# A change to a kernel

A Trainium2 kernel in raw Bass. Each change is traced through the code before it is run; then its result is given, and at the end why.

## The inputs

The reference program's inputs, by name, type and shape:

~~~text
x: float32 [1024, 512]
src: int32 [17408]
dst: int32 [17408]
L0_gnn_W: float32 [512, 512]
L0_gnn_b: float32 [512]
L0_gnn_diffusion_weights: float32 [4]
L0_ffn_Wg: float32 [512, 64]
L0_ffn_bg: float32 [64]
L0_ffn_W1: float32 [64, 512, 256]
L0_ffn_b1: float32 [64, 256]
L0_ffn_W2: float32 [64, 256, 512]
L0_ffn_b2: float32 [64, 512]
L0_ffn_gamma: float32 [512]
L0_ffn_beta: float32 [512]
L1_gnn_W1: float32 [512, 1024]
L1_gnn_att_src1: float32 [8, 128]
L1_gnn_att_dst1: float32 [8, 128]
L1_gnn_b1: float32 [1024]
L1_gnn_W2: float32 [1024, 512]
L1_gnn_att_src2: float32 [8, 64]
L1_gnn_att_dst2: float32 [8, 64]
L1_gnn_b2: float32 [512]
L1_ffn_Wr: float32 [512, 8]
L1_ffn_br: float32 [8]
L1_ffn_W1: float32 [8, 512, 256]
L1_ffn_b1: float32 [8, 256]
L1_ffn_W2: float32 [8, 256, 512]
L1_ffn_b2: float32 [8, 512]
~~~

## The kernel

This version passes the check below. Parts that the changes do not touch are left out, as marked.

~~~python
from contextlib import ExitStack
import concourse.bass as bass
from concourse import mybir
ALU = mybir.AluOpType
ACT = mybir.ActivationFunctionType
F32 = mybir.dt.float32
F32R = mybir.dt.float32r
BF16 = mybir.dt.bfloat16
F16 = mybir.dt.float16
I32 = mybir.dt.int32
U32 = mybir.dt.uint32
X = mybir.AxisListType.X
RMAX = bass.bass_isa.ReduceOp.max
P = 128
KIB = 1024
# ... lines 16 to 18 left out
def build(nc, ins, out):
    x_d, src_d, dst_d = ins["x"], ins["src"], ins["dst"]
    N, D = x_d.shape
    E = src_d.shape[0]
    NT = N // P
# ... lines 24 to 29 left out
    HEADS, CH1 = ins["L1_gnn_att_src1"].shape
# ... lines 31 to 38 left out
    with ctx:
# ... lines 40 to 49 left out
        def place(name, shape, dt, at):
            return nc.alloc_sbuf_tensor_at(name, shape, dt, offset=BASE + at)
# ... lines 52 to 54 left out
        PS = ctx.enter_context(nc.psum_tensor("PS", [P, 8, 512], F32))
# ... lines 56 to 59 left out
        mask = place("mask", [P, NT, N], BF16, 80 * KIB)
        iota = place("iota", [P, N], F16, 96 * KIB)
        ident = place("ident", [P, P], F32, 98 * KIB)
        onesb = place("onesb", [P, P], BF16, 98 * KIB + 512)
        before = place("before", [P, P], BF16, 98 * KIB + 768)
# ... lines 65 to 84 left out
        def bcast(v, n):
            return v.rearrange("(o n) -> o n", o=1).to_broadcast([P, n])
# ... lines 87 to 92 left out
        def layernorm(name, src, xln, xT, loaded=None, vectors=None):
# ... lines 94 to 96 left out
            with nc.Block() as block:
                @block.vector
                def _(dve):
# ... lines 100 to 119 left out
                    for t in range(NT):
                        dve.tensor_scalar(xln[:, t, :], src[:, t, :], mv[:, t, 0:1], rs[:, t:t + 1],
                                          ALU.subtract, ALU.mult).then_inc(s_tiles, 1)
                @block.scalar
                def _(act):
# ... lines 125 to 129 left out
                    for t in range(NT):
                        act.wait_ge(s_turned, t + 1)
                        act.copy(xT[:, :, t * P:(t + 1) * P],
                                 PS[:, t % 2, :].rearrange("p (k n) -> p k n", k=KD)).then_inc(s_moved, 1)
                @block.tensor
                def _(pe):
# ... lines 136 to 138 left out
                    for t in range(NT):
# ... lines 140 to 142 left out
                        for k in range(KD):
                            last = pe.transpose(PS[:, t % 2, k * P:(k + 1) * P], xln[:, t, k * P:(k + 1) * P],
                                                ident[:])
# ... lines 146 to 170 left out
        both = place("both", [P, 2, N], F32, 176 * KIB)
# ... lines 172 to 186 left out
        with nc.Block() as block:
# ... lines 188 to 196 left out
            def _(pool):
# ... lines 198 to 211 left out
                pool.memset(ident[:], 0.0)
                link(pool.memset(before[:], 1.0))
                pool.affine_select(before[:], before[:], [[1, P]], ALU.is_gt, 0.0, base=0, channel_multiplier=-1)
                pool.affine_select(ident[:], ident[:], [[1, P]], ALU.not_equal, 1.0, base=0,
# ... lines 216 to 218 left out
                def own_edge(t):
                    own = slice(t * P, (t + 1) * P)
                    pool.wait_ge(s_mask, t + 1)
                    link(pool.affine_select(mask[:, t, own], mask[:, t, own], [[1, P]], ALU.not_equal, 0.0, base=0,
# ... lines 223 to 225 left out
                for i in range(NT):
                    own = slice(i * P, (i + 1) * P)
                    pool.wait_ge(s_raw, i + 1)
                    pool.tensor_tensor(both[:, i % 2, own], both[:, i % 2, own], ident[:], ALU.add).then_inc(s_both, 1)
                    link(pool.tensor_tensor(CT[:, i, own], CT[:, i, own], ident[:], ALU.add))
                own_edge(NT - 1)
            @block.vector
            def _(dve):
# ... lines 234 to 264 left out
                link(dve.tensor_tensor(CNT, HI, LO, ALU.subtract))
                link(dve.tensor_tensor_scan(END, CNT, CNT, 0.0, ALU.add, ALU.bypass))
                link(dve.tensor_tensor(BEG, END, CNT, ALU.subtract))
                link(dve.tensor_tensor(DEL, LO, BEG, ALU.subtract))
# ... lines 269 to 286 left out
                def remainder(t):
                    dve.wait_ge(s_hi0, t + 1)
                    dve.tensor_tensor(by_tile(lo_x, t), PS[:, 5, :].rearrange("p (k n) -> p k n", k=KD),
                                      hi_x[:, t, :].bitcast(F32).rearrange("p (k n) -> p k n", k=KD), ALU.subtract
# ... lines 291 to 317 left out
            def _(act):
                def turned_x(t):
                    act.wait_ge(s_xt, t + 1)
                    act.copy(by_tile(xT, t), PS[:, 4, :].rearrange("p (k n) -> p k n", k=KD)).then_inc(s_xtm, 1)
                def turned_C(t):
                    act.wait_ge(s_ctt, t + 1)
                    PC = PS[:, 6:8, :].rearrange("p a (i n) -> p (a i) n", n=P)
                    act.copy(by_tile(CT, t), PC)
# ... lines 326 to 332 left out
                def higher(t):
                    act.wait_ge(s_h0, t + 1)
                    act.copy(hi_x[:, t, :], PS[:, 5, :]).then_inc(s_hi0, 1)
                def masked_out(t):
                    act.activation(mask[:, t, :], PS[:, 2 * (t % 2):2 * (t % 2) + 2, :].rearrange("p a n -> p (a n)"),
# ... lines 338 to 345 left out
                for t in range(NT):
                    act.wait_ge(s_tile, t + 1)
                    act.copy(C[:, t, :], PS[:, 2 * (t % 2):2 * (t % 2) + 2, :].rearrange("p a n -> p (a n)")
# ... lines 349 to 364 left out
            def _(pe):
                pe.wait_ge(s_const, 1)
                pe.wait_ge(s_eflt, 1)
                for a, e in enumerate((srcf, dstf)):
                    for c in range(EC):
                        last = pe.transpose(PS[:, 0, (EC * a + c) * EQ:(EC * a + c + 1) * EQ],
                                            e[:, c * P:(c + 1) * P], ident[0:EQ, 0:EQ])
# ... lines 372 to 375 left out
                def turn_x(t):
# ... lines 377 to 379 left out
                    for k in range(KD):
                        mm = pe.transpose(PS[:, 4, k * P:(k + 1) * P], xln[:, t, k * P:(k + 1) * P], ident[:])
                    mm.then_inc(s_xt, 1)
                def turn_C(t):
# ... lines 384 to 386 left out
                    for i in range(NT):
                        mm = pe.transpose(PS[:, 6 + i // 4, (i % 4) * P:(i % 4 + 1) * P], C[:, t, i * P:(i + 1) * P],
                                          ident[:])
# ... lines 390 to 442 left out
        class Vectors:
# ... lines 444 to 457 left out
            def load(self, sp):
# ... lines 459 to 466 left out
                for j, w in enumerate(("L1_gnn_W1", "L1_gnn_W1", "L1_gnn_W2", "L1_gnn_W2")):
                    half = ins[w].rearrange("(g k p) n -> g p k n", g=2, p=P)[j % 2]
                    sp.dma_start(self.wc[:, n * j:n * (j + 1), :].rearrange(
                        "p (k c) n -> p k (c n)", c=half.shape[2] // 512), half).then_inc(self.s_wc[j], 16)
            def clear(self, pool):
                pool.memset(self.att2T[:], 0.0).then_inc(self.s_zero, 1)
            def turn_att(self, pe):
                pe.wait_ge(self.s_att, 64)
                pe.transpose(PS[:, 4, 0:2 * HEADS], self.att1[:], ident[0:2 * HEADS, 0:2 * HEADS])
                pe.transpose(PS[:, 4, 2 * HEADS:3 * HEADS], self.att2[:], ident[0:HEADS, 0:HEADS]
                             ).then_inc(self.s_attp, 1)
            def turned(self, pe, i):
# ... lines 479 to 481 left out
                for b in range(4):
                    mm = pe.transpose(PS[:, 5 + i % 2, b * P:(b + 1) * P], self.wc[:, i, b * P:(b + 1) * P], ident[:])
# ... lines 484 to 505 left out
            def move_att(self, act):
                act.wait_ge(self.s_attp, 1)
                act.wait_ge(self.s_zero, 1)
                act.copy(self.att1T[:], PS[:, 4, 0:2 * HEADS])
                for a in range(2):
                    for half in range(2):
                        own = slice(half * CH2, (half + 1) * CH2)
                        last = act.copy(self.att2T[own, :, 2 * a + half], PS[own, 4, 2 * HEADS + a * HEADS // 2:
                                                                              2 * HEADS + (a + 1) * HEADS // 2])
                last.then_inc(self.s_attm, 1)
            def move(self, act, first, last):
                for i in range(first, last):
# ... lines 518 to 520 left out
                    act.copy(self.wct[:, i % 2, :], PS[:, 5 + i % 2, :]).then_inc(self.s_wtm, 1)
# ... lines 522 to 524 left out
                act.copy(v1[:].rearrange("p k n -> p (k n)"), PS[:, 7, 0:KD * 2 * HEADS])
                act.copy(v2[:].rearrange("p k n -> p (k n)"), PS[:, 7, KD * 2 * HEADS:(KD + KF) * 2 * HEADS])
        vectors = Vectors()
        with nc.Block() as block:
# ... lines 529 to 559 left out
            def _(act):
                for i in range(1, STEPS + 1):
                    for t in range(NT):
# ... lines 563 to 573 left out
                        if i < STEPS:
                            act.copy(hi[(i + 1) % 2][:, t, :], cur[:, n % 2, :]).then_inc(s_hi, 1)
            @block.vector
            def _(dve):
# ... lines 578 to 587 left out
                for i in range(1, STEPS + 1):
                    for t in range(NT):
# ... lines 590 to 604 left out
                        else:
                            dve.wait_ge(s_hi, n + 1)
                            dve.tensor_tensor(lo[(i + 1) % 2][:, t, :], cur[:, n % 2, :],
                                              hi[(i + 1) % 2][:, t, :].bitcast(F32), ALU.subtract).then_inc(s_lo, 1)
# ... lines 609 to 611 left out
        def routing(name, X0, K, logits_w, bias_d, b2_d, flat, NB, xs, xln, xT, sb, prefetch, vectors=None):
# ... lines 613 to 628 left out
            with nc.Block() as block:
# ... lines 630 to 647 left out
                def _(pe):
# ... lines 649 to 669 left out
                    for t in range(NT):
                        mm = pe.transpose(PS[0:X0, t // 4, (t % 4) * P:(t % 4 + 1) * P], sw[:, t, :], ident[:])
                    mm.then_inc(s_tw, 1)
                @block.scalar
                def _(act):
                    if K == 1:
                        act.wait_ge(s_lead, 1)
                        act.activation(sb["gate"][:], sm[:], ACT.Exp).then_inc(s_gate, 1)
                    for t in range(NT if K > 1 else 0):
                        act.wait_ge(s_ready, t + 1)
                        act.activation(lg[:, t, :], lg[:, t, :], ACT.Exp, bias=nm[:, t:t + 1],
# ... lines 681 to 684 left out
                    act.copy(swT[:], PS[0:X0, 0:2, :].rearrange("p a n -> p (a n)")).then_inc(s_twm, 1)
                @block.vector
                def _(dve):
# ... lines 688 to 715 left out
                    last = dve.tensor_tensor(M[:].rearrange("p t k e -> p (t k) e"),
                                             iotaf[:, 0:X0].unsqueeze(1).to_broadcast([P, NT * K, X0]),
                                             idxf[:].rearrange("p t k -> p (t k)").unsqueeze(2).to_broadcast(
# ... lines 719 to 729 left out
                    def over_tokens(v):
                        return v[:].unsqueeze(1).to_broadcast([P, NT, X0])
                    rank = PS[:, 2, 0:NT * X0].rearrange("p (t e) -> p t e", e=X0)
                    if flat:
                        summed(off, cnt)
                        link(dve.tensor_tensor(off[:], off[:], cnt[:], ALU.subtract))
                        link(dve.tensor_tensor(G[:], rank, over_tokens(off), ALU.add))
                    else:
                        link(dve.tensor_scalar(first[:], cnt[:], float(P), None, ALU.min))
                        link(dve.tensor_tensor(more[:], cnt[:], first[:], ALU.subtract))
                        summed(off, first)
                        summed(offo, more)
                        link(dve.tensor_tensor(offo[:], offo[:], more[:], ALU.subtract))
                        link(dve.tensor_scalar(offo[:], offo[:], off[:, X0 - 1:X0], None, ALU.add))
                        link(dve.tensor_tensor(off[:], off[:], first[:], ALU.subtract))
                        link(dve.scalar_tensor_tensor(beg[:], offo[:], float(-P), off[:], ALU.add, ALU.subtract))
# ... lines 746 to 748 left out
                    link(dve.tensor_tensor(MG[:], M[:], G[:].unsqueeze(2).to_broadcast([P, NT, K, X0]), ALU.mult))
# ... lines 750 to 775 left out
                    link(dve.tensor_tensor(beg[:], cum[:], nb[:], ALU.subtract))
# ... lines 777 to 781 left out
                    def over_blocks(v):
                        return v[0:lanes, :].unsqueeze(1).to_broadcast([lanes, NO, X0])
# ... lines 784 to 789 left out
                    link(dve.tensor_tensor(c0[:], c0[:], c1[:], ALU.subtract))
# ... lines 791 to 875 left out
        def wait(eng, s, v):
            if not isinstance(v, int) or v > 0:
                eng.wait_ge(s, v)
# ... lines 879 to 887 left out
        def experts(tag, blocks, table, W1_d, W2_d, b1_d, xs, ys, rows, loop, s_w, fetched, owner=None, picked=None,
# ... lines 889 to 899 left out
            with nc.Block() as block:
                @block.gpsimd
                def _(pool):
# ... lines 903 to 906 left out
                    def fetch(e):
                        wait(pool, s_t, e - 3)
# ... lines 909 to 928 left out
                def _(sp):
# ... lines 930 to 932 left out
                    def body(e, g, j, last):
                        wait(sp, s_y, e - 3)
# ... lines 935 to 949 left out
                def _(pe):
                    pe.wait_ge(s_b1, 16)
                    for c in range(HC):
                        mm = pe.transpose(PS[:, 6, c * NX:(c + 1) * NX], b1s[0:NX, c * P:(c + 1) * P],
                                          ident[0:NX, 0:NX])
                    mm.then_inc(s_b1t, 1)
                    def turn(e, g, j):
                        pe.wait_ge(s_xg[j % 4], (g * (WR // 4) + j // 4 + 1) * 16)
                        wait(pe, s_tm, e - 1)
                        for k in range(KD):
                            mm = pe.transpose(PS[:, j % 2, k * P:(k + 1) * P], xg[:, j % 4, k * P:(k + 1) * P], ident[:])
                        mm.then_inc(s_t, 1)
                    def hidden(e, g, j):
                        pe.wait_ge(s_w[j], (g + 1) * 32)
                        pe.wait_ge(s_tm, e + 1)
                        wait(pe, s_hm, e - 1)
# ... lines 966 to 970 left out
                    def output(e, j):
                        pe.wait_ge(s_hm, e + 1)
                        wait(pe, s_ym, e - 1)
# ... lines 974 to 987 left out
                def _(act):
                    act.wait_ge(s_b1t, 1)
                    act.copy(b1T[:, :, 0:NX], PS[:, 6, 0:HC * NX].rearrange("p (c e) -> p c e", c=HC)).then_inc(s_b1m, 1)
                    act.wait_ge(s_b1m, 1)
                    def body(e, g, j, last):
                        col = expert(act, e)
                        act.wait_ge(s_h, e + 1)
                        wait(act, s_y, e - 1)
# ... lines 996 to 1001 left out
                    def store(e, j):
# ... lines 1003 to 1005 left out
                        wait(act, s_ys[0], 16 * (e + 1))
# ... lines 1007 to 1014 left out
                def _(dve):
                    def turned(e, j):
                        dve.wait_ge(s_t, e + 1)
                        wait(dve, s_h, e - 1)
                        dve.tensor_copy(xgT[:, j % 2, :, :].rearrange("p k n -> p (k n)"), PS[:, j % 2, :]
                                        ).then_inc(s_tm, 1)
                    def moved(e, fours, j):
                        dve.wait_ge(s_y, e + 1)
                        if picked is None:
                            wait(dve, s_ys[0], 16 * (e - 2))
                        else:
                            wait(dve, s_ys[j], 16 * fours)
# ... lines 1027 to 1042 left out
        with nc.Block() as block:
# ... lines 1044 to 1066 left out
            def _(pe):
                def body(j):
                    pe.wait_ge(s_xg, (j + 1) * 16)
                    for k in range(KD):
                        mm = pe.transpose(PS[:, 0, k * P:(k + 1) * P], xg[:, 0, k * P:(k + 1) * P], ident[:])
# ... lines 1072 to 1125 left out
        with nc.Block() as block:
# ... lines 1127 to 1144 left out
            def _(pe):
# ... lines 1146 to 1152 left out
                for t in range(NT):
# ... lines 1154 to 1156 left out
                    for k in range(KD):
                        mm = pe.transpose(PS[:, 3, k * P:(k + 1) * P], xln[:, t, k * P:(k + 1) * P], ident[:])
# ... lines 1159 to 1184 left out
            def _(act):
                def h_moved(t):
                    act.wait_ge(s_h, t + 1)
                    act.copy(h1[:, t, 0:HEADS // 2, 0:CH1],
                             PS[:, 4 + t % 2, :].rearrange("p (h c) -> p h c", c=CH1)).then_inc(s_hm, 1)
                    act.wait_ge(s_hq, t + 1)
                    q = slice(t % 2 * FH1 // 2, (t % 2 + 1) * FH1 // 2)
                    act.copy(h1[:, t, HEADS // 2:HEADS // 2 + 2, 0:CH1],
                             PS[:, 6, q].rearrange("p (h c) -> p h c", c=CH1)).then_inc(s_hqm, 1)
# ... lines 1194 to 1197 left out
                for t in range(NT):
# ... lines 1199 to 1205 left out
                    if t:
                        h_moved(t - 1)
                    act.wait_ge(s_xt, t + 1)
                    act.copy(by_tile(xT, t), PS[:, 3, :].rearrange("p (k n) -> p k n", k=KD)).then_inc(s_xtm, 1)
            @block.vector
            def _(dve):
# ... lines 1212 to 1235 left out
                def added(t):
                    o = o0[:, t % 4, :]
                    if t == 0:
                        dve.wait_ge(s_gb, 16)
                    link(dve.scalar_tensor_tensor(o, o, mv[:, t, 0:1], gamma[:], ALU.subtract, ALU.mult))
                    dve.wait_ge(s_sqrt, t + 1)
                    rooted(one(ve, t), one(sq, t), one(tq, t))
                    link(dve.tensor_scalar(one(tq, t), one(tq, t), 0.5, None, ALU.mult))
                    link(dve.reciprocal(one(rs, t), one(tq, t)))
                    link(dve.scalar_tensor_tensor(x[:, t, :], o, one(rs, t), x[:, t, :], ALU.mult, ALU.add))
                    link(dve.bn_stats(st2[:, t, :], x[:, t, :]))
                    link(dve.bn_aggr(mv2[:, t, :], st2[:, t, :]))
                    dve.tensor_scalar(one(ve2, t), mv2[:, t, 1:2], LN_EPS, None, ALU.add).then_inc(s_stat2, 1)
                def scaled(t):
                    dve.wait_ge(s_sqrt2, t + 1)
                    rooted(one(ve2, t), one(sq2, t), one(tq2, t))
                    link(dve.tensor_scalar(one(tq2, t), one(tq2, t), 0.5, None, ALU.mult))
                    link(dve.reciprocal(one(rs2, t), one(tq2, t)))
                    dve.scalar_tensor_tensor(one(nmr2, t), mv2[:, t, 0:1], -1.0, one(rs2, t), ALU.mult, ALU.mult
                                             ).then_inc(s_rs2, 1)
                summed(0)
                for t in range(NT):
                    added(t)
                    if t + 1 < NT:
                        summed(t + 1)
                    scaled(t)
                dve.wait_ge(s_ab, NT)
                dve.tensor_copy(ab[:].rearrange("p t h -> p (t h)"), PS[:, 7, 0:NT * 2 * HEADS])
        x2T = place("x2T", [P, KF, N], F32, 16 * KIB)
        as02 = place("as02", [P, NT, HEADS], F32, 97 * KIB + 256)
        b1T2 = place("b1T2", [P, HEADS], F32, 97 * KIB + 512)
        dn = place("dn", [P, 12], F32, 97 * KIB + 544)
        rd = place("rd", [P, 12], F32, 97 * KIB + 608)
        spare = place("spare", [P, HEADS], F32, 97 * KIB + 672)
        mrow = place("mrow", [P, 2, NT], F32, 97 * KIB + 704)
        zx = place("zx", [P, NT], F32, 97 * KIB + 768)
        zy = place("zy", [P, NT], F32, 97 * KIB + 864)
        q4 = place("q4", [P, 2, NT], F32, 97 * KIB + 800)
        RING = 4
        PR = 4
# ... lines 1276 to 1281 stand in the diff
        PT = place("PT", [P, PR, N], F32, 161 * KIB)
        adb = place("adb", [P, 2, N], F32, 185 * KIB)
        qb = place("qb", [P, 2, N], F32, 193 * KIB)
        o1 = place("o1", [P, 9, CH1], F32, 201 * KIB)
        def wide(first_bank):
            return PS[:, first_bank:first_bank + 2, :].rearrange("p a n -> p (a n)")
        def attend(tag, KI, CH, xT, W, W_d, v, h, bias_d, adr, qdr, final):
            F = HEADS * CH
            FH = F // 2
            PER = min(512 // (CH + 1), 4)
            NBK = -(-NT // PER)
# ... lines 1293 to 1299 stand in the diff
            if final:
                UNITS = [[(t, 0, slice(0, FH), slice(0, FH))] for t in range(NT)] + quarters
                H0 = 6
                H_AT = (0, 1), (0, 3), (1, 1), (1, 5), (2, 1), (2, 5), (3, 5), (4, 1), (4, 5), (5, 1)
# ... lines 1304 to 1311 stand in the diff
            assert H0 + len(H_AT) == len(UNITS)
            def h_units(hd, s):
                if not final:
                    if hd < HEADS - 2:
                        return 2 if s == NT - 1 else 0
                    return 2 + s // 2 + 1
# ... lines 1318 to 1326 stand in the diff
                if hd == 0:
                    return FIRST[s]
# ... lines 1329 to 1336 stand in the diff
                bias = place(tag + "_bias", [P, F], F32, 16 * KIB)
                zo = place(tag + "_zo", [P, NT, F], F32, 129 * KIB)
                zt = place(tag + "_zt", [P, 2, F], F32, 18 * KIB)
                oT = place(tag + "_oT", [CH + 1, N], F32, 201 * KIB)
            s_ad, s_qb = [sem(f"{tag}_ad{j}") for j in range(2)], [sem(f"{tag}_qb{j}") for j in range(2)]
            s_w = [sem(f"{tag}_w{j}") for j in range(2)]
            s_q0, s_q0m = sem(tag + "_q0"), sem(tag + "_q0_moved")
            s_sel, s_high, s_rest, s_mid, s_last, s_a3 = (
                sem(f"{tag}_{k}") for k in ("sel", "a_high", "a_rest", "a_mid", "a_last", "a_parts"))
            rest = place(tag + "_rest", [2 * HEADS, N], F32, 157 * KIB)
            mid = place(tag + "_mid", [2 * HEADS, N], BF16, 173 * KIB)
            s_a, s_am, s_row, s_b, s_bm, s_h, s_hm, s_ones, s_as, s_max, s_q, s_qc, s_qrow = (
                sem(f"{tag}_{k}") for k in ("a", "am", "row", "b", "bm", "h", "hm", "ones", "as", "max", "q", "qc",
                                            "qrow"))
            s_bias, s_relu, s_sum, s_all, s_exp, s_O, s_ev, s_tr, s_xm, s_chain = (
                sem(f"{tag}_{k}") for k in ("bias", "relu", "sum", "scores", "exp", "O", "ev", "tr", "xm", "chain"))
            s_oT, s_z, s_ze, s_ln = (sem(f"{tag}_{k}") for k in ("oT", "z", "ze", "ln"))
            with nc.Block() as block:
                @block.sync
                def _(sp):
                    for half in range(2 if final else 0):
                        sp.dma_start(W[half][:], W_d.rearrange(
                            "(k p) n -> p k n", p=P)[:, :, half * FH:(half + 1) * FH]).then_inc(s_w[half], 16)
                    if not final:
                        with nc.allow_non_contiguous_dma(reason="one value per head and partition"):
                            sp.dma_start(b1T2[:], bias_d.rearrange("(h c) -> c h", c=CH)).then_inc(s_bias, 16)
                    sp.wait_ge(s_am, 1)
                    sp.dma_start(adr, aTs[:]).then_inc(s_row, 16)
                    sp.wait_ge(s_row, 16)
                    for hd in range(HEADS):
                        if hd >= 2:
                            sp.wait_ge(s_exp, NT * (hd - 1))
                        sp.dma_start(adb[:, hd % 2, :], bcast(adr[HEADS + hd], N)).then_inc(s_ad[hd % 2], 16)
                        if hd:
                            sp.wait_ge(s_q, hd + 1)
                            with nc.allow_non_contiguous_dma(reason="one value per tile and partition"):
                                sp.dma_start(qdr[hd].rearrange("(t p) -> p t", p=P), q4[:, hd % 2, :]
                                             ).then_inc(s_qrow, 16)
                            sp.wait_ge(s_qrow, 16 * hd)
                            sp.dma_start(qb[:, hd % 2, :], bcast(qdr[hd], N)).then_inc(s_qb[hd % 2], 16)
                        if final and hd == HEADS - 1:
# ... lines 1378 to 1380 left out
                def _(pool):
# ... lines 1382 to 1384 left out
                    def q(hd):
                        pool.wait_ge(s_max, NT * hd + NT)
# ... lines 1387 to 1390 left out
                        link(pool.tensor_tensor(zx[:], a_dst, zx[:], ALU.subtract), 4 * hd + 4)
                        wait(pool, s_qrow, 16 * (hd - 2))
# ... lines 1393 to 1395 left out
                    pool.memset(sel[:], 0.0).then_inc(s_sel, 1)
                    pool.wait_ge(s_sel, 1)
                    for at in (0, 32, 64):
                        own = slice(at, at + 2 * HEADS)
                        pool.tensor_copy(sel[own, :], ident[own, own])
                    pool.wait_ge(s_high, 1)
                    pool.tensor_tensor(rest[:], aTs[:], a3[0:2 * HEADS, :], ALU.subtract).then_inc(s_rest, 1)
                    pool.wait_ge(s_mid, 1)
                    pool.tensor_tensor(rest[:], rest[:], mid[:], ALU.subtract).then_inc(s_last, 1)
                    pool.wait_ge(s_bm, 1)
                    q(0)
                    pool.wait_ge(s_a3, 1)
                    for k in range(PAIRS):
                        hd, s = k // NT, k % NT
                        if k == 0:
                            pool.wait_ge(s_q0m, 1)
                        elif s == 0:
                            pool.wait_ge(s_qb[hd % 2], 16 * (hd // 2 + hd % 2))
                        wait(pool, s_exp, k - RING + 1)
                        pool.tensor_tensor(am[:, k % RING, :], CT[:, s, :], qb[:, hd % 2, :], ALU.add
                                           ).then_inc(s_sum, 1)
                        if k in Q_AFTER:
                            q(Q_AFTER[k])
                @block.scalar
                def _(act):
                    def relu(k):
                        hd, s = k // NT, k % NT
                        if s == 0:
                            act.wait_ge(s_ad[hd % 2], 16 * (hd // 2 + 1))
                        wait(act, s_all, k)
                        act.activation(RELU, adb[:, hd % 2, :], ACT.Relu, bias=ab[:, s, hd:hd + 1]
                                       ).then_inc(s_relu, 1)
                    def exp(k):
                        hd, s = k // NT, k % NT
                        act.wait_ge(s_all, k + 1)
                        wait(act, s_O, k - PR + 1)
                        act.activation(PT[:, k % PR, :], am[:, k % RING, :], ACT.Exp, bias=as02[:, s, hd:hd + 1],
                                       scale=1 - NEG_SLOPE).then_inc(s_exp, 1)
                    def moved(hd):
                        act.wait_ge(s_O, NT * hd + NT)
                        wait(act, s_tr, hd)
                        act.copy(oT[:], PS[0:CH + 1, 0:2, :].rearrange("p a n -> p (a n)")).then_inc(s_oT, 1)
                    def out(hd, half):
                        act.wait_ge(s_tr, 2 * hd + half + 1)
                        act.activation(x2T[:, hd, half * 512:(half + 1) * 512], PS[:, 3, :], ACT.Relu,
                                       bias=b1T2[:, hd:hd + 1]).then_inc(s_xm, 1)
                    def h_moved(i, bank):
                        act.wait_ge(s_h, i + 1)
                        t, half, columns_in, _ = UNITS[i][0]
                        tiles, heads = len(UNITS[i]), (columns_in.stop - columns_in.start) // CH
                        first = half * HEADS // 2 + columns_in.start // CH if half < 2 else HEADS - 2
                        act.copy(h[:, t:t + tiles, first:first + heads, 0:CH],
                                 PS[:, bank, 0:tiles * heads * CH].rearrange("p (t h c) -> p t h c", h=heads, c=CH)
                                 ).then_inc(s_hm, 1)
                    act.wait_ge(s_a, 1)
                    act.copy(aTs[:], PS[0:2 * HEADS, 4:6, :].rearrange("p a n -> p (a n)")).then_inc(s_am, 1)
# ... lines 1452 to 1475 stand in the diff
                            relu(k + 1)
                        exp(k)
                        if (hd, s) in H_MOVED:
                            h_moved(H_MOVED[hd, s], 3)
                        if final and s == 0 and hd:
                            moved(hd - 1)
                        if not final and s == 6 and hd:
                            out(hd - 1, 0)
                        if not final and s == 1 and hd >= 2:
                            out(hd - 2, 1)
                    if not final:
                        out(HEADS - 2, 1)
                        out(HEADS - 1, 0)
                        out(HEADS - 1, 1)
                    else:
                        moved(HEADS - 1)
                        for t in range(NT):
                            act.wait_ge(s_z, t + 1)
                            act.activation(zt[:, t % 2, :], zo[:, t, :], ACT.Exp, bias=nmt[:, t:t + 1],
                                           accum_out=sq[:, t:t + 1]).then_inc(s_ze, 1)
                            act.wait_ge(s_ze, t + 1)
                        act.activation(ve[:], sq[:], ACT.Ln).then_inc(s_ln, 1)
                @block.vector
                def _(dve):
                    def link(ins, n, s=s_chain):
                        ins.then_inc(s, 1)
                        dve.wait_ge(s, n)
                    def maxed(hd, t):
                        if t == 0:
                            dve.wait_ge(s_as, hd + 1)
# ... lines 1506 to 1512 stand in the diff
                        dve.wait_ge(s_relu, k + 1)
                        dve.tensor_tensor(am[:, k % RING, :], RELU, am[:, k % RING, :], ALU.add).then_inc(s_all, 1)
                    def normed(hd):
                        if final:
                            dve.wait_ge(s_tr, hd + 1)
                        else:
                            dve.wait_ge(s_O, NT * hd + NT)
                        bank = 2 if final else 0
                        O = PS[:, bank:bank + NBK, 0:PER * (CH + 1)].rearrange("p b (t c) -> p b t c", c=CH + 1)
                        link(dve.tensor_scalar(dn[:, 0:NBK * PER].rearrange("p (b t) -> p b t", t=PER), O[:, :, :, CH],
                                               1e-16, None, ALU.add), 2 * hd + 1)
                        link(dve.reciprocal(rd[:, 0:NBK * PER], dn[:, 0:NBK * PER]), 2 * hd + 2)
                        scale = rd[:, 0:NBK * PER].rearrange("p (b t) -> p b t", t=PER).unsqueeze(3).to_broadcast(
                            [P, NBK, PER, CH])
                        if final:
                            dst = zo[:, :, hd * CH:(hd + 1) * CH]
                        else:
                            wait(dve, s_tr, 2 * hd)
                            dst = o1[:, 0:NBK * PER, :]
                        dst = dst.rearrange("p (b t) c -> p b t c", t=PER)
                        if final:
                            dve.tensor_tensor(dst, O[:, :, :, 0:CH], scale, ALU.mult).then_inc(s_ev, 1)
                        else:
                            for b in range(NBK):
                                dve.tensor_tensor(dst[:, b, :, :], O[:, b, :, 0:CH], scale[:, b, :, :], ALU.mult
                                                  ).then_inc(s_ev, 1)
                    if final:
                        dve.wait_ge(s_b, 1)
                        dve.tensor_copy(ab[:].rearrange("p t h -> p (t h)"), PS[:, 3, 0:NT * 2 * HEADS]
                                        ).then_inc(s_bm, 1)
                        dve.wait_ge(s_bm, 1)
# ... lines 1544 to 1553 stand in the diff
                        if hd and s == (4 if final else 1):
                            normed(hd - 1)
                        for ahead, t in maxima(hd, s):
                            maxed(ahead, t)
                    normed(HEADS - 1)
                    if final:
                        dve.wait_ge(s_ev, HEADS * EVS)
                        dve.wait_ge(s_bias, 16)
                        n = 2 * HEADS
                        for t in range(NT):
                            n += 2
                            link(dve.tensor_tensor(zo[:, t, :], zo[:, t, :], bias[:], ALU.add), n - 1)
                            link(dve.tensor_reduce(dn[:, 0:1], zo[:, t, :], X, ALU.max), n)
                            dve.tensor_scalar(nmt[:, t:t + 1], dn[:, 0:1], -1.0, None, ALU.mult).then_inc(s_z, 1)
                            dve.wait_ge(s_z, t + 1)
                        dve.wait_ge(s_ln, 1)
                        link(dve.tensor_tensor(ve[:], ve[:], nmt[:], ALU.subtract), n + 1)
                        for t in range(NT):
                            last = dve.scalar_tensor_tensor(x[:, t, :], zo[:, t, :], ve[:, t:t + 1], x[:, t, :],
                                                            ALU.subtract, ALU.add)
                        link(last, n + 2)
                @block.tensor
                def _(pe):
                    if final:
                        for half in range(2):
                            for k in range(KI):
                                mm = pe.matmul(PS[0:2 * HEADS, 4 + half, :], v[:, k, :],
                                               xT[:, k, half * 512:(half + 1) * 512],
                                               start=(k == 0), stop=(k == KI - 1))
                        mm.then_inc(s_a, 1)
                        pe.wait_ge(s_am, 1)
                        for t in range(NT):
                            mm = pe.transpose(PS[:, 3, t * 2 * HEADS:(t + 1) * 2 * HEADS], aTs[:, t * P:(t + 1) * P],
                                              ident[0:2 * HEADS, 0:2 * HEADS])
                        mm.then_inc(s_b, 1)
                    else:
                        for t in range(NT):
                            mm = pe.transpose(PS[0:2 * HEADS, 4 + t // 4, (t % 4) * P:(t % 4 + 1) * P], ab[:, t, :],
                                              ident[:])
# ... lines 1593 to 1608 stand in the diff
                        for tile, half, columns_in, columns_out in UNITS[i]:
                            for k in range(KI):
                                mm = pe.matmul(PS[:, bank, columns_out], xT[:, k, tile * P:(tile + 1) * P],
                                               W[half][:, k, columns_in], start=(k == 0), stop=(k == KI - 1))
                        mm.then_inc(s_h, 1)
                    def h_ready(hd, s):
                        wait(pe, s_hm, h_units(hd, s))
                    def gather(hd, s):
                        h_ready(hd, s)
                        pe.wait_ge(s_exp, NT * hd + s + 1)
                        for d in range(NT):
                            if s == 0 and d % PER == 0:
                                wait(pe, s_ev, NBK * (hd - 1) + d // PER + 1)
                            mm = pe.matmul(PS[:, d // PER, (d % PER) * (CH + 1):(d % PER + 1) * (CH + 1)],
                                           PT[:, (NT * hd + s) % PR, d * P:(d + 1) * P], h[:, s, hd, :],
                                           start=(s == 0 and d % PER == 0),
                                           stop=(s == NT - 1 and d in (NT - 1, *range(PER - 1, NT, PER))))
                        mm.then_inc(s_O, 1)
                    def columns(hd, s):
                        if s == 0:
                            wait(pe, s_oT, hd)
                        h_ready(hd, s)
                        pe.wait_ge(s_exp, NT * hd + s + 1)
                        for half in range(2):
                            mm = pe.matmul(PS[0:CH + 1, half, :], h[:, s, hd, :],
                                           PT[:, (NT * hd + s) % PR, half * 512:(half + 1) * 512], start=(s == 0),
                                           stop=(s == NT - 1))
                        mm.then_inc(s_O, 1)
                    def rows(hd, moved):
                        pe.wait_ge(s_oT, hd + 1)
                        wait(pe, s_ev, hd)
                        wait(pe, s_hm, moved)
                        for d in range(NT):
                            mm = pe.transpose(PS[:, 2 + d // PER, (d % PER) * (CH + 1):(d % PER + 1) * (CH + 1)],
                                              oT[:, d * P:(d + 1) * P], ident[0:CH + 1, 0:CH + 1])
                        mm.then_inc(s_tr, 1)
                    def turned(hd, half, moved):
                        pe.wait_ge(s_ev, EVS * (hd + 1))
                        wait(pe, s_xm, 2 * hd + half)
                        pe.wait_ge(s_hm, moved)
                        for d in range(NT // 2):
                            mm = pe.transpose(PS[:, 3, d * P:(d + 1) * P], o1[:, half * NT // 2 + d, :], ident[:])
                        mm.then_inc(s_tr, 1)
                    def q_row(hd):
# ... lines 1653 to 1659 stand in the diff
                    if final:
# ... lines 1661 to 1675 stand in the diff
                        if k in A_ROW:
                            a_row(A_ROW[k])
                        columns(hd, s) if final else gather(hd, s)
                        if (hd, s) in H_AFTER:
                            wait(pe, s_hm, H_AFTER[hd, s])
                            if final:
                                wait(pe, s_ev, hd if s > 2 else hd - 1)
                            else:
                                wait(pe, s_xm, turns)
                            h_tile(H_AFTER[hd, s], 3)
                        if final and s == 2 and hd:
                            rows(hd - 1, h_before(hd, s))
                        if not final and s in (3, 7) and hd:
                            turned(hd - 1, s // 7, h_before(hd, s))
                            turns += 1
                    if final:
                        rows(HEADS - 1, len(UNITS))
                    else:
                        turned(HEADS - 1, 0, len(UNITS))
                        turned(HEADS - 1, 1, len(UNITS))
        phase()
        attend("a1", KD, CH1, xT, W1t, None, v1, h1, ins["L1_gnn_b1"], a_dram[0], q_dram[0], False)
        h2 = place("h2", [P, NT, HEADS, CH2 + 1], F32, 112 * KIB)
        W2t = [place(f"W2t{j}", [P, KF, HEADS * CH2 // 2], F32, at * KIB) for j, at in ((0, 129), (1, 177))]
        phase()
        attend("a2", KF, CH2, x2T, W2t, ins["L1_gnn_W2"], v2, h2, ins["L1_gnn_b2"], a_dram[1], q_dram[1], True)
        xln3 = place("xln3", [P, NT, D], F32, 48 * KIB)
        xT3 = place("xT3", [P, KD, N], F32, 64 * KIB)
        r1 = router_buffers("r1", NX1, 1, NB1, False, 176 * KIB)
        assert NX1 == WR
        def last_experts(sp):
            for e in range(NX1):
                load_weights(sp, ins["L1_ffn_W1"], ins["L1_ffn_W2"], slice(e, e + 1), e, s_w1)
        assert r1["end"] <= ARENA
        phase()
        layernorm("ln3", x, xln3, xT3)
        phase()
        routing("rt1", NX1, 1, ins["L1_ffn_Wr"], ins["L1_ffn_br"], ins["L1_ffn_b2"], False, NB1,
                xs_dram[1], xln3, xT3, r1, last_experts)
# ... lines 1715 to 1767 left out
~~~

## The check

Each version is built for the chip and then run in the instruction-level simulator with its race detector on. The run must end, and the outputs must be finite and agree with the reference within bounds. A version can fail by a data race, a semaphore race, a deadlock, NaN or inf, wrong values, a read of memory that it has not written, or a refusal by the build. The simulator fills memory that was never written with NaN and refuses most reads of bytes that still belong to an earlier tile.

## Change 1, to the kernel above

~~~diff
--- before.py
+++ after.py
@@ -1276,6 +1276,7 @@
         aTs = place("aTs", [2 * HEADS, N], F32, 102 * KIB)
         a3 = place("a3", [P, N], BF16, 110 * KIB)
         sel = place("sel", [P, 2 * HEADS], BF16, 97 * KIB + 896)
+        warm = place("warm", [P, 1], F32, 97 * KIB + 928)
         A3 = 64 + 2 * HEADS
         masked = place("masked", [P, N], F32, 106 * KIB)
         am = place("am", [P, RING, N], F32, 145 * KIB)
@@ -1293,7 +1294,12 @@
             SLOPE = 1 / NEG_SLOPE
             PAIRS = HEADS * NT
             EVS = 1 if final else NBK
-            RELU, ASB = wide(4), wide(6)
+            RELU = wide(4)
+            SECOND = 2 if final else 1
+            def row_bank(hd):
+                return SECOND if hd == 1 else 6
+            def unit_bank(i):
+                return i % 2 if final else (0, 3, 0)[i]
             FQ = FH // 2
             quarters = [[(t + n, 1, slice(q * FQ, (q + 1) * FQ), slice(n * FQ, (n + 1) * FQ)) for n in range(2)]
                         for q in range(2) for t in range(0, NT, 2)]
@@ -1304,8 +1310,8 @@
             else:
                 UNITS = [[(NT - 1, 0, slice(0, FH), slice(0, FH))], [(NT - 1, 1, slice(0, FQ), slice(0, FQ))],
                          *([(t, 2, slice(0, FQ), out) for t, _, _, out in unit] for unit in quarters[NT // 2:])]
-                H0 = 2
-                H_AT = (0, 1), (0, 5), (1, 1), (2, 1)
+                H0 = 3
+                H_AT = (0, 1), (0, 5), (1, 1)
             H_AFTER = dict(zip(H_AT, range(H0, len(UNITS))))
             LATE = 3 if final else 2
             H_MOVED = {(hd + (s + LATE) // NT, (s + LATE) % NT): i for (hd, s), i in H_AFTER.items()}
@@ -1318,9 +1324,7 @@
                 if hd < HEADS // 2:
                     return s + 1
                 return NT + (hd - HEADS // 2) // 2 * (NT // 2) + s // 2 + 1
-            EARLY = 5
-            FIRST = {0: ((1, 5),), 1: ((1, 6),), 2: ((1, 7),), 3: ((2, 0), (2, 1)), 4: ((2, 2), (2, 3)),
-                     5: ((2, 4), (2, 5)), 6: ((2, 6), (2, 7)), 7: ((3, 0),)}
+            FIRST = {**{s: ((2, s),) for s in range(5)}, 5: ((2, 5), (2, 6)), 6: ((2, 7),), 7: ((3, 0),)}
             LATER = ({0: (1,), 1: (2,), 2: (3,), 3: (4,), 5: (5, 6), 6: (7,)} if final else
                      {0: (1,), 2: (2,), 3: (3,), 4: (4, 5), 5: (6,), 6: (7,)})
             def maxima(hd, s):
@@ -1329,8 +1333,8 @@
                 if s == NT - 1:
                     return ((hd + 3, 0),) if hd + 3 < HEADS else ()
                 return tuple((hd + 2, t) for t in LATER.get(s, ())) if hd + 2 < HEADS else ()
-            A_ROW = {1: 2, **{8 * (hd - 3) + 6: hd for hd in range(3, HEADS)}}
-            Q_AFTER = {4: 1, 7: 2, **{NT * (hd - 1) + 2: hd for hd in range(3, HEADS)}}
+            A_ROW = {0: 2, **{8 * (hd - 3) + 6: hd for hd in range(3, HEADS)}}
+            Q_AFTER = {1: 1, **{NT * (hd - 1) + 2: hd for hd in range(2, HEADS)}}
             def h_before(hd, s):
                 return H0 + sum(at < (hd, s) for at in H_AFTER)
             if final:
@@ -1452,24 +1456,26 @@
                     act.wait_ge(s_am, 1)
                     act.wait_ge(s_sel, 1)
                     act.copy(a3[0:2 * HEADS, :], aTs[:]).then_inc(s_high, 1)
-                    h_moved(0, 0)
+                    h_moved(0, unit_bank(0))
                     act.wait_ge(s_rest, 1)
                     act.copy(mid[:], rest[:]).then_inc(s_mid, 1)
-                    h_moved(1, 1)
+                    h_moved(1, unit_bank(1))
                     act.wait_ge(s_mid, 1)
                     act.copy(a3[32:32 + 2 * HEADS, :], mid[:])
                     act.wait_ge(s_last, 1)
                     act.copy(a3[64:64 + 2 * HEADS, :], rest[:]).then_inc(s_a3, 1)
+                    act.activation(warm[:], ident[:, 0:1], ACT.Exp)
                     for i in range(2, H0 - 2):
-                        h_moved(i, i % 2)
+                        h_moved(i, unit_bank(i))
                     act.wait_ge(s_q0, 1)
-                    act.copy(qb[:, 0, :], PS[:, 2:4, :].rearrange("p a n -> p (a n)")).then_inc(s_q0m, 1)
+                    act.copy(qb[:, 0, :], RELU).then_inc(s_q0m, 1)
                     if not final:
                         act.wait_ge(s_bias, 16)
                     act.wait_ge(s_bm, 2)
+                    act.wait_ge(s_q0m, 1)
                     relu(0)
                     for i in range(max(2, H0 - 2), H0):
-                        h_moved(i, i % 2)
+                        h_moved(i, unit_bank(i))
                     for k in range(PAIRS):
                         hd, s = k // NT, k % NT
                         if k + 1 < PAIRS:
@@ -1506,7 +1512,7 @@
                             wait(dve, s_q, hd - 1)
                         wait(dve, s_max, NT * hd + t)
                         dve.memset(spare[:, t:t + 1], 0.0)
-                        dve.tensor_tensor_reduce(masked[:], ASB, mask[:, t, :], 1.0, -3.0e38, ALU.subtract, ALU.max,
+                        dve.tensor_tensor_reduce(masked[:], wide(row_bank(hd)), mask[:, t, :], 1.0, -3.0e38, ALU.subtract, ALU.max,
                                                  mrow[:, hd % 2, t:t + 1]).then_inc(s_max, 1)
                     def counted(k):
                         dve.wait_ge(s_sum, k + 1)
@@ -1544,10 +1550,9 @@
                     else:
                         dve.sem_inc(s_bm, 1)
                     dve.tensor_scalar(as02[:], ab[:, :, 0:HEADS], NEG_SLOPE, None, ALU.mult).then_inc(s_bm, 1)
-                    for t in range(NT):
-                        maxed(0, t)
-                    for t in range(EARLY):
-                        maxed(1, t)
+                    for hd in range(2):
+                        for t in range(NT):
+                            maxed(hd, t)
                     for k in range(PAIRS):
                         hd, s = k // NT, k % NT
                         counted(k)
@@ -1593,16 +1598,16 @@
                         mm.then_inc(s_a, 1)
                         pe.wait_ge(s_am, 1)
                     def a_row(hd):
-                        wait(pe, s_max, NT * hd)
+                        wait(pe, s_max, NT * (hd if hd > 2 else hd - 1))
                         if hd >= 2:
                             pe.wait_ge(s_a3, 1)
                             for half in range(2):
-                                mm = pe.matmul(PS[:, 6 + half, :], sel[0:A3, hd:hd + 1].to_broadcast([A3, P]),
+                                mm = pe.matmul(PS[:, row_bank(hd) + half, :], sel[0:A3, hd:hd + 1].to_broadcast([A3, P]),
                                                a3[0:A3, half * 512:(half + 1) * 512], start=True, stop=True)
                             mm.then_inc(s_as, 1)
                             return
                         for half in range(2):
-                            mm = pe.matmul(PS[:, 6 + half, :], ident[0:2 * HEADS, hd:hd + 1].to_broadcast([2 * HEADS, P]),
+                            mm = pe.matmul(PS[:, row_bank(hd) + half, :], ident[0:2 * HEADS, hd:hd + 1].to_broadcast([2 * HEADS, P]),
                                            aTs[:, half * 512:(half + 1) * 512], start=True, stop=True)
                         mm.then_inc(s_as, 1)
                     def h_tile(i, bank):
@@ -1653,7 +1658,7 @@
                         pe.wait_ge(s_q, hd + 1)
                         pe.wait_ge(s_bm, 1)
                         for t in range(NT):
-                            mm = pe.matmul(PS[:, 2 + t // 4, (t % 4) * P:(t % 4 + 1) * P],
+                            mm = pe.matmul(PS[:, 4 + t // 4, (t % 4) * P:(t % 4 + 1) * P],
                                            q4[:, hd % 2, t:t + 1].to_broadcast([P, P]), ident[:], start=True, stop=True)
                         mm.then_inc(s_q0, 1)
                     a_row(0)
@@ -1661,15 +1666,17 @@
                         pe.wait_ge(s_w[0], 16)
                     for i in range(H0):
                         wait(pe, s_hm, i - 1)
-                        h_tile(i, i % 2)
-                        if i == (H0 - 3 if final else H0 - 1):
+                        h_tile(i, unit_bank(i))
+                        if i == 0:
+                            pe.wait_ge(s_bm, 1)
+                            a_row(1)
+                        if i == (H0 - 3 if final else 1):
                             q_row(0)
-                            a_row(1)
                     if final:
                         pe.wait_ge(s_w[1], 16)
                     pe.wait_ge(s_hm, H0)
-                    pe.wait_ge(s_q0m, 1)
                     pe.wait_ge(s_ones, 1)
+                    pe.wait_ge(s_max, 2 * NT)
                     turns = 0
                     for k in range(PAIRS):
                         hd, s = k // NT, k % NT
~~~

### Trace

1. Hunks in order, without judgement.
 - New `warm`, [P,1] F32 at 97 KiB+928.
 - `ASB` goes. Row 1 of the source scores moves to `SECOND` (banks 1-2 in a1, 2-3 in a2), other rows stay in 6-7; `unit_bank` is (0,3,0) in a1 and i%2 in a2.
 - a1: `H0` 2→3, `H_AT` loses (2,1).
 - `EARLY` goes; `FIRST` rescheduled.
 - `A_ROW`: row 2 at k=0. `Q_AFTER`: q(1) after 1, q(2) after 10.
 - Scalar: `unit_bank`, a `warm` Exp, qb copied from banks 4-5, new wait on `s_q0m`.
 - Vector: reads `wide(row_bank(hd))`; 16 maxima before the loop.
 - Tensor: `a_row` threshold and banks, `q_row` to banks 4-5, `a_row(1)` after unit 0 behind `s_bm`, PE's `s_q0m` wait replaced by `s_max` 16.

2. Shapes. `x2T[:, hd, ...]` and `o1` make CH1 = 128 in a1, `CT`/`PS` slices make N = 1024 and NT = 8; FH filling a 512-column bank gives F = 1024, HEADS = 8. a1: PER = 3, NBK = 3, so gather uses banks 0-2 and bank 3 serves h units and `turned`. a2: columns use 0-1, rows 2-3.

3. Does `warm` overlap anything printed? `zy` 864+32 = 896; `sel` 896+16·2 = 928; `warm` 928-932, below `ident` at 98 KiB. Nothing reads it, its source `ident[:, 0:1]` was filled long before, and the two writes are in separate blocks on one engine. A Scalar Exp from SBUF to SBUF fp32 is legal. Offsets meet without overlap.

4. Assert `H0 + len(H_AT) == len(UNITS)` in a1: units are 2 + `quarters[4:]` (4) = 6; 3+3 = 6. a2: 6+10 = 16 = 8+8. It holds.

5. a1 startup on PE. Transposes fill banks 4-5; `pe.wait_ge(s_am, 1)`; `a_row(0)` writes 6-7 (threshold -8, skipped by `wait`). Unit 0 to bank 0. `s_bm`≥1 comes from `dve.sem_inc(s_bm, 1)`. `a_row(1)` threshold 0, writes banks 1-2, `s_as`=2. Unit 1 to bank 3. `q_row(0)` waits `s_q` 1 and writes banks 4-5. Are those still being read for `aTs`? No: `s_am` was waited. Unit 2 waits `s_hm` 1, so bank 0 was emptied by `h_moved(0, 0)`.

6. Scalar against this. h_moved(0,bank 0), h_moved(1,bank 3), the a3 parts, warm, then `range(2, 1)` is empty. `s_q0`=1, copy from `RELU`, `s_q0m`. Does `relu(0)` overwrite 4-5 under that copy? `act.wait_ge(s_q0m, 1)` stands before it. Then `range(2,3)` does h_moved(2, 0), `s_hm`=3, which is PE's `pe.wait_ge(s_hm, H0)`. `q_row` depends on q(0), which needs `s_max` 8 from row 0 alone; row 0 needs only `s_as` 1. No cycle.

7. Does gather(0,0) overwrite banks 1-2 while VectorE still takes row 1's maxima? `pe.wait_ge(s_max, 2 * NT)` is 16, the count after maxed(1,7), each maximum being chained by `wait(dve, s_max, NT * hd + t)`. VectorE needs only `s_as` 2 for row 1, already issued. During the maxima ScalarE is in banks 0, 3, 4, 5 and PE, apart from `a_row(1)` itself, writes 0, 3, 4, 5, so the bank-collision rule in the Trainium skill's PSUM page is not touched by rows 6-7 or 1-2.

8. a2 startup. Scores' transposes go to bank 3; VectorE copies `ab` out and increments `s_bm`. Is `a_row(1)` into 2-3 early? PE now waits `s_bm` 1 after unit 0. Units 0-5 alternate banks 0-1: i=2 waits `s_hm` 1, i=5 waits 4. Scalar moves 0,1,2,3, then waits `s_q0`; PE issues `q_row(0)` at i=3, whose `wait(pe, s_hm, 2)` is met. After relu(0), units 4 and 5 move, `s_hm`=6. The first main-loop use of bank 3, unit 6 at (0,1), follows `s_max` 16. Ordered.

9. `a_row` thresholds. Row 2 at k=0: 8·1 = 8, and banks 6-7 held row 0, so 8 maxima suffice; 16 were already waited. Row 3 at k=6: 24, reached by maxed(2,7) after counted(6). Can PE, blocked there before gather(6), hold counted(6) up? relu(6) needs `s_all` 6 and comes after exp(4), which needs `s_O` 1; sum 6 needs `s_exp` 3. None needs gather 6. It clears.

10. Maxima. `FIRST` gives (2,0)..(2,4), (2,5)+(2,6), (2,7), (3,0): row 2 in full, in order. `LATER` then supplies t=1..7 for row hd+2, and s=7 supplies (hd+3,0). maxed(2,0) after counted(0) needs `s_as` 3, issued at PE k=0.

11. Q path. q(1) after pool k=1 needs `s_max` 16: met without the loop. q(2) after k=10 needs 24 (counted(6)); sum 10 needs `s_exp` 7, fine. Sync for hd=2 waits `s_exp` 8, `s_q` 3, then fills qb[0] for pool k=16. q(2) overwrites `q4[:, 0]`: PE's reading ended before `s_q0m`, which pool waited at k=0. maxed(3,0) after counted(7) waits `s_q` 2 for mrow[1]; q(1) is done at pool k=1. `wait(pool, s_qrow, 16 * (hd - 2))` is 0 for q(2) and 16 for q(3), covering q4[1]. No cycle.

12. Removed PE wait on `s_q0m`. It guarded banks 2-3 before gather or rows; q_row no longer writes there, and PE never writes 4-5 again in the block. Nothing is exposed.

13. a1 h units in bank 3. Units 3,4,5 at (0,1),(0,5),(1,1), moved at (0,3),(0,7),(1,3). Unit 5 at k=9 waits `s_hm` 5, met at (0,7). `turned(0,0)` at (1,3): h_before = 6, waits `s_hm` 6; Scalar moves unit 5 after exp(11), which needs only `s_O` 8. `h_units` for heads 6-7 asks at most 2+4 = 6; bank 3 is clear of `turned` before each h tile, since `turns` is still 0. Closed.

14. Names: `ASB` and `EARLY` have no use in the printed lines after the change. `RELU` remains. The masked reduction has one PSUM input, as the skill's PSUM page requires of VectorE.

15. Weighing: no fault was met. The riskiest new access is row 1's scores in banks that gather (a1) or unit 6 and rows (a2) later overwrite; `pe.wait_ge(s_max, 2 * NT)` closes it. Next is relu(0) over the qb source, closed by `act.wait_ge(s_q0m, 1)`. The forecast is a pass, the remaining doubt lying in left-out placements.

Verdict before the run: it passes the check (chance of passing: 88 in 100).

### Result

The version passed the check. It also gave the right result on a Trainium2 chip.

## Why change 1 passed

A near version failed with a data race:

~~~text
PsumBankConflict: PSUM bank conflict (core 0): PE WRITE(PS) and the earlier DVE READ(PS) both use PSUM bank 3, partitions 0-31, and nothing orders them: the earlier instruction is DVE instruction #1196 and engine PE is only synchronized with DVE instructions through #1195.
Prior Instruction I-9580 : DVE TensorCopy wait:S[a2_b]>=1 out=[dt.float32@ab_6161_set:[[128, 128], [1, 128]]] in=[dt.float32@PS_set+1536:[[4096, 128], [1, 128]]]  update:S[a2_bm]++1
[cut]
~~~

From that version to this one:

~~~diff
--- before.py
+++ after.py
@@ -1669,4 +1669,5 @@
                         h_tile(i, unit_bank(i))
                         if i == 0:
+                            pe.wait_ge(s_bm, 1)
                             a_row(1)
                         if i == (H0 - 3 if final else 1):
~~~

The weakest place is `a_row(1)` in the second `attend` call. There `SECOND = 2`, so source row 1 is written to banks 2 and 3. Bank 3 still holds the transposed scores that VectorE empties with `dve.tensor_copy(ab[:]...`, `PS[:, 3, 0:NT * 2 * HEADS]`, which then increments `s_bm`.

On the PE queue only `a_row(0)` (banks 6 and 7) and unit 0 (bank 0) stand between those transposes and `a_row(1)`, and neither waits for that copy. The added `pe.wait_ge(s_bm, 1)` does.

The near version lacks exactly that line. Its message names a PE write and the DVE TensorCopy from `PS_set+1536` (3 × 512, bank 3), which updates `a2_bm`, with PE synchronized only through #1195 and the copy being #1196. The message does not name the PE instruction; it is likely `a_row(1)`'s second half.

The `pe.wait_ge(s_bm, 1)` inside `q_row` comes too late, at unit 3. In the earlier kernel `a_row(1)` followed `q_row(0)` and wrote banks 6 and 7, so it was safe.

The rule is in the message and in the Trainium skill's PSUM page: two engines on one bank and quadrant need ordering, and a collision raises an error. The near version on a chip: not run.

The trace in hindsight. The forecast was right. Step 8 decided it: it asked whether `a_row(1)` reaches banks 2 and 3 too early and closed that with the `s_bm` wait after unit 0, the line the near version lacks. Step 15 ranked the `s_max` wait as the riskiest place, but the near run shows the `s_bm` wait is also needed. The recounts agree: 6 and 16 units, thresholds 8 and 24, `s_O` 8 for exp(11), bank 3 cleared at (0,3), (0,7) and (1,3). Step 11's use of `s_q` 2 for `mrow` rests partly on left-out lines of `q`; the lines of `maxed` and `maxima` that steps 10 and 11 use are all printed. The pass settles the doubt about left-out placements for this check, and the separate chip run gave the right result.

To carry over. When a PE write is moved to another PSUM bank and earlier in the queue, check for each call of the shared function which engine last reads that bank, and find what orders the write after that read, such as a wait on that read's semaphore ahead of the write.
